# A change to a kernel

A Trainium2 kernel in Tile for eight cores. Each change is traced through the code before it is run; then its result is given, and at the end why.

## The inputs

From the reference program:

~~~python
kernel_name = 'mk_vit_tower_d1_tok_img768_r4_28b017'
~~~

The reference program's inputs, by name, type and shape, before any split over the cores:

~~~text
x: bfloat16 [64, 3, 224, 224]
L0_tok_W: bfloat16 [192, 768]
L0_tok_b: bfloat16 [192]
L0_tok_class_token: bfloat16 [1, 192]
L0_tok_pos_embed: bfloat16 [197, 192]
L0_attn_w_q: bfloat16 [8, 192, 96]
L0_attn_w_k: bfloat16 [8, 192, 96]
L0_attn_w_v: bfloat16 [8, 192, 96]
L0_attn_w_o: bfloat16 [8, 96, 192]
L0_attn_rel_emb: bfloat16 [8, 199, 96, 1]
L0_ffn_qkv_w: bfloat16 [192, 2304]
L0_ffn_qkv_b: bfloat16 [2304]
L0_ffn_q_norm_w: bfloat16 [64]
L0_ffn_q_norm_b: bfloat16 [64]
L0_ffn_k_norm_w: bfloat16 [64]
L0_ffn_k_norm_b: bfloat16 [64]
L0_ffn_wg_w: bfloat16 [192, 10]
L0_ffn_wg0_w: bfloat16 [192, 2]
L0_ffn_wg1_w: bfloat16 [192, 2]
L0_ffn_proj_w: bfloat16 [768, 192]
L0_ffn_proj_b: bfloat16 [192]
~~~

## The kernel

This version passes the check below.

~~~python
import concourse.bass as bass
import concourse.tile as tile
from concourse import mybir
from concourse.masks import make_identity
BF = mybir.dt.bfloat16
F32 = mybir.dt.float32
ACT = mybir.ActivationFunctionType
ALU = mybir.AluOpType
AX = mybir.AxisListType.X
NIMG = 8
NPAIR = 4
NXS = 3
NV1 = 4
NV2 = 3
NRS = 2
SEQ = 197
T = 99
T0 = (0, 98)
KROWS = (98, 99)
D = 192
H1, D1 = 8, 96
H2, D2 = 12, 64
PW = 2 * SEQ
XW = SEQ * 16
PERIOD = 21.0
LN_EPS = 1e-5
GATE_EPS = 1.1920928955078125e-07
def input_shard_spec():
    return {"x": (("core_a", "core_b", "hbm"), None, None, None)}
def kernel(tc, ins, outs):
    nc = tc.nc
    out = outs[0]
    PSUM = bass.MemoryType.PSUM
    with tc.tile_pool(name="const", bufs=1) as cp, \
         tc.tile_pool(name="work", bufs=2) as wp, \
         tc.tile_pool(name="ps", bufs=2, space=PSUM) as psp, \
         tc.tile_pool(name="pm", bufs=4, space=PSUM) as pmp:
        K = Kern(tc, nc, ins, out, cp, wp, psp, pmp)
        K.setup()
        K.run()
class Kern:
    def __init__(self, tc, nc, ins, out, cp, wp, psp, pmp):
        self.tc, self.nc, self.ins, self.out = tc, nc, ins, out
        self.cp, self.wp, self.psp, self.pmp = cp, wp, psp, pmp
        self.la = 0.0
        self.lv = 0.0
        self.lg = 0.0
        self.rings = {"s": (2, []), "m": (4, [])}
    def S(self):
        self.rings["s"][1].append(0.0)
        return self.psp.tile([128, 2, 512], F32, name="ps_s", tag="s")
    def M(self, dt=F32):
        self.rings["m"][1].append(0.0)
        if dt is F32:
            return self.pmp.tile([128, 512], F32, name="ps_m", tag="m")
        return self.pmp.tile([128, 1024], BF, name="ps_mb", tag="m")
    def act(self, out, in_, func, n, **kw):
        self.la += 70 + 0.833 * n
        return self.nc.scalar.activation(out, in_, func, **kw)
    def evac(self, out, in_, n, rate=1.04):
        if self.la + 0.833 * n <= self.lv + rate * n:
            self.act(out, in_, ACT.Copy, n)
        else:
            self.lv += 70 + rate * n
            self.nc.vector.tensor_copy(out, in_)
    def setup(self):
        nc, ins, cp = self.nc, self.ins, self.cp
        nc.scalar.preload_act_table_set("natural_log_exp_and_others")
        wn0 = self.wp.tile([128, 768], BF, name="wn0", tag="P2", bufs=3)
        wn1 = self.wp.tile([64, 768], BF, name="wn1", tag="P2", bufs=3)
        nc.sync.dma_start(out=wn0[:], in_=ins["L0_tok_W"][0:128, :])
        nc.scalar.dma_start(out=wn1[:], in_=ins["L0_tok_W"][128:192, :])
        self.X = []
        for n in range(NXS):
            self.X.append(cp.tile([96, XW], BF, name=f"x{n}"))
        self.load_x(0)
        self.ident = cp.tile([128, 128], BF, name="ident")
        make_identity(nc, self.ident[:])
        for n in range(NXS):
            nc.gpsimd.memset(self.X[n][:, 0:8], 0.0)
        pos = cp.tile([T, 2, D], BF, name="pos")
        brow = cp.tile([T, 2, D], BF, name="brow")
        for t in range(2):
            nc.scalar.dma_start(out=pos[:, t, :], in_=ins["L0_tok_pos_embed"][T0[t]:T0[t] + T, :])
            nc.scalar.dma_start(out=brow[:, t, :], in_=ins["L0_tok_b"][None, :].to_broadcast([T, D]))
        nc.scalar.dma_start(out=brow[0:1, 0, :], in_=ins["L0_tok_class_token"][:, :])
        self.tab = cp.tile([T, 2, D], F32, name="tab")
        nc.vector.tensor_add(self.tab[:], pos[:], brow[:])
        self.load_x(1)
        self.rel = self.wp.tile([100, 2, H1, D1], BF, name="rel", tag="P1", bufs=3)
        nc.scalar.dma_start(out=self.rel[:, 0], in_=ins["L0_attn_rel_emb"][:, 0:100, :, 0].rearrange("h j d -> j h d"))
        nc.scalar.dma_start(out=self.rel[0:99, 1], in_=ins["L0_attn_rel_emb"][:, 100:199, :, 0].rearrange("h j d -> j h d"))
        self.w1 = {}
        for k in "qkv":
            a = cp.tile([96, H1, D1], BF, name=f"w{k}0")
            b = cp.tile([96, H1, D1], BF, name=f"w{k}1")
            src = ins[f"L0_attn_w_{k}"]
            nc.sync.dma_start(out=a[:], in_=src[:, 0:96, :].rearrange("h e d -> e h d"))
            nc.sync.dma_start(out=b[:], in_=src[:, 96:192, :].rearrange("h e d -> e h d"))
            self.w1[k] = (a, b)
        self.wo = cp.tile([128, 6, D], BF, name="wo")
        nc.sync.dma_start(out=self.wo[:], in_=ins["L0_attn_w_o"][:, :, :].rearrange("h d e -> (h d) e").rearrange("(c p) e -> p c e", p=128))
        self.load_x(2)
        W2a = cp.tile([96, 2304], BF, name="w2a")
        W2b = cp.tile([97, 2304], BF, name="w2b")
        nc.sync.dma_start(out=W2a[:], in_=ins["L0_ffn_qkv_w"][0:96, :])
        nc.sync.dma_start(out=W2b[0:96, :], in_=ins["L0_ffn_qkv_w"][96:192, :])
        nc.sync.dma_start(out=W2b[96:97, :], in_=ins["L0_ffn_qkv_b"][None, :])
        ga = cp.tile([96, 14], BF, name="ga")
        gb = cp.tile([97, 14], BF, name="gb")
        nc.gpsimd.memset(gb[:], 0.0)
        for nm, c0, c1 in (("wg1", 0, 2), ("wg0", 2, 4), ("wg", 4, 14)):
            nc.sync.dma_start(out=ga[:, c0:c1], in_=ins[f"L0_ffn_{nm}_w"][0:96, :])
            nc.sync.dma_start(out=gb[0:96, c0:c1], in_=ins[f"L0_ffn_{nm}_w"][96:192, :])
        self.ga, self.gb = ga, gb
        self.W2a, self.W2b = W2a, W2b
        self.wp_ = cp.tile([128, 6, D], BF, name="wproj")
        nc.sync.dma_start(out=self.wp_[:], in_=ins["L0_ffn_proj_w"][:, :].rearrange("(c p) e -> p c e", p=128))
        self.pb = cp.tile([T, D], BF, name="pb")
        nc.sync.dma_start(out=self.pb[:], in_=ins["L0_ffn_proj_b"][None, :].to_broadcast([T, D]))
        nw = cp.tile([128, 3], BF, name="nw")
        for i in range(2):
            for c, nm in enumerate(("q_norm_w", "k_norm_w", "q_norm_b")):
                nc.sync.dma_start(out=nw[64 * i:64 * i + 64, c:c + 1], in_=ins[f"L0_ffn_{nm}"][:, None])
        self.wt = cp.tile([96, 8, D], BF, name="wt")
        wq0 = self.wp.tile([128, 8, 96], BF, name="wq0p", tag="sq")
        wq1 = self.wp.tile([64, 8, 96], BF, name="wq1p", tag="sq")
        nc.scalar.activation(wq0[:].rearrange("p ix (half k) -> p ix half k", half=2), wn0[:].rearrange("p (k half ix) -> p ix half k", half=2, ix=8), ACT.Copy)
        nc.vector.tensor_copy(wq1[:].rearrange("p ix (half k) -> p ix half k", half=2), wn1[:].rearrange("p (k half ix) -> p ix half k", half=2, ix=8))
        for g in range(2):
            ps = self.M(BF)
            for i in range(4):
                ix = 4 * g + i
                for (w, lo, hi) in ((wq0, 0, 128), (wq1, 128, 192)):
                    src = w[:, ix, :]
                    nc.tensor.transpose(ps[0:96, i * D + lo:i * D + hi], src, self.ident[0:hi - lo, 0:hi - lo])
            nc.vector.tensor_copy(self.wt[:, 4 * g:4 * g + 4, :], ps[0:96, 0:4 * D].rearrange("p (i e) -> p i e", e=D))
        self.eps = cp.tile([128, 1], F32, name="eps")
        nc.vector.memset(self.eps[:], LN_EPS)
        self.V1 = []
        self.V2 = []
        for n in range(NV1):
            v = cp.tile([T, 2, H1, 98], BF, name=f"v1_{n}")
            nc.gpsimd.memset(v[:, :, :, 96:97], 1.0)
            self.V1.append(v)
        for n in range(NV2):
            v = cp.tile([T, 2, H2, 66], BF, name=f"v2_{n}")
            nc.gpsimd.memset(v[:, :, :, 64:65], 1.0)
            self.V2.append(v)
        self.nw = nw
        self.Rall = cp.tile([T, NIMG, 2, H1 + H2], F32, name="rall")
        self.recv = [cp.tile([T, 8, 2 * D], BF, name=f"recv{n}") for n in range(NRS)]
    def load_x(self, n):
        nc, x = self.nc, self.ins["x"]
        eng = nc.sync
        for half in range(2):
            st = 16 - 8 * half
            for c in range(3):
                p0 = 48 * half + 16 * c
                eng.dma_start(
                    out=self.X[n % NXS][p0:p0 + 16, st:st + 14 * 224].rearrange("p (y w) -> p y w", w=224),
                    in_=x[n, c].rearrange("(y i) w -> i y w", i=16))
    def setup_bias(self):
        nc, cp = self.nc, self.cp
        es = cp.tile([100, 2, H1], F32, name="es")
        nc.vector.reduce_sum(es[:, 0], self.rel[:, 0], axis=AX)
        nc.vector.reduce_sum(es[0:99, 1], self.rel[0:99, 1], axis=AX)
        idf = cp.tile([100, 100], F32, name="idf")
        make_identity(nc, idf[:])
        ps = self.M()
        nc.tensor.transpose(ps[0:8, 0:100], es[:, 0], idf[:])
        nc.tensor.transpose(ps[0:8, 100:199], es[0:99, 1], idf[0:99, 0:99])
        eb = cp.tile([8, 199], F32, name="eb")
        nc.scalar.activation(eb[:], ps[0:8, 0:199], ACT.Exp)
        rr = cp.tile([8, 394], BF, name="rr")
        nc.vector.tensor_copy(rr[:, 0:97], eb[:, 198:199].to_broadcast([8, 97]))
        nc.vector.tensor_copy(rr[:, 97:296], eb[:, ::-1])
        nc.vector.tensor_copy(rr[:, 296:394], eb[:, 0:1].to_broadcast([8, 98]))
        d1 = nc.dram_tensor("toep_vec", [8, 394], BF)
        d2 = nc.dram_tensor("toep_mat", [8, SEQ, SEQ], BF)
        nc.scalar.dma_start(out=d1[:, :], in_=rr[:])
        nc.scalar.dma_start(out=d2[:, :, :], in_=bass.AP(tensor=d1[:, :].tensor, offset=196, ap=[[394, 8], [-1, SEQ], [1, SEQ]]))
        self.E = cp.tile([T, H1, 2, SEQ], BF, name="E")
        for t in range(2):
            nc.scalar.dma_start(out=self.E[:, :, t, :], in_=d2[:, T0[t]:T0[t] + T, :].rearrange("h k q -> k h q"))
    def setup2(self):
        nc, cp = self.nc, self.cp
        for w, r in ((self.W2a, 96), (self.W2b, 97)):
            v = w[:, 0:1536].rearrange("p (h d) -> p h d", d=64)
            mu = cp.tile([r, 24], F32, name=f"mu{r}")
            nc.vector.reduce_sum(mu[:], v, axis=AX)
            nc.vector.tensor_scalar_mul(mu[:], mu[:], 1.0 / 64)
            nc.vector.tensor_tensor(v, v, mu[:].unsqueeze(2).to_broadcast([r, 24, 64]), ALU.subtract)
        self.Av = cp.tile([128, 1], F32, name="Av")
        self.Bv = cp.tile([128, 1], F32, name="Bv")
        kw = cp.tile([128, 1], F32, name="kw")
        nc.vector.tensor_scalar_mul(kw[:], self.nw[:, 1:2], 0.125)
        nc.vector.tensor_mul(self.Av[:], self.nw[:, 0:1], kw[:])
        nc.vector.tensor_mul(self.Bv[:], self.nw[:, 2:3], kw[:])
        self.selss = cp.tile([128, 3, 32], BF, name="selss")
        nc.gpsimd.memset(self.selss[:], 0.0)
        for s in range(3):
            for i in range(2):
                nc.gpsimd.memset(self.selss[64 * i:64 * i + 64, s, 2 * s + i:2 * s + i + 1], 1.0 / 64)
        i4 = cp.tile([128, 6], BF, name="i4")
        for g in range(4):
            nc.vector.tensor_copy(i4[32 * g:32 * g + 32, :], self.ident[32 * g:32 * g + 32, 32 * g:32 * g + 6])
        self.selb = cp.tile([128, 3, 2, 64], BF, name="selb")
        nc.vector.tensor_copy(self.selb[:], i4[:].rearrange("p (s i) -> p s i", i=2).unsqueeze(3).to_broadcast([128, 3, 2, 64]))
        self.idx = cp.tile([T, 2, 10], F32, name="idx")
        nc.gpsimd.iota(self.idx[:], pattern=[[0, 2], [-1, 10]], base=16, channel_multiplier=0, allow_small_or_imprecise_dtypes=True)
    def ln(self, h, a):
        nc, wp = self.nc, self.wp
        xh = wp.tile([T, 2, D], BF, name=f"xh{a}", bufs=2)
        st = wp.tile([T, 2, 6], F32, name="st", bufs=4)
        mv = wp.tile([T, 2, 2], F32, name="mv", bufs=4)
        rs = wp.tile([T, 2, 1], F32, name="rs", bufs=4)
        for t in range(2):
            nc.vector.bn_stats(st[:, t, :], h[:, t, :])
        for t in range(2):
            nc.vector.bn_aggr(mv[:, t, :], st[:, t, :])
        self.act(rs[:], mv[:, :, 1:2], ACT.Ln, 100, bias=self.eps[0:T, :])
        self.act(rs[:], rs[:], ACT.Exp, 100, scale=-0.5)
        self.lv += 1000
        for t in range(2):
            nc.vector.tensor_scalar(xh[:, t, :], h[:, t, :], mv[:, t, 0:1], rs[:, t, :],
                                    op0=ALU.subtract, op1=ALU.mult)
        return xh
    def xpose(self, xh, ones):
        nc, wp = self.nc, self.wp
        x = wp.tile([97, 2, SEQ], BF, name="xt" + ("b" if ones else "a"), bufs=2)
        if ones:
            nc.gpsimd.memset(x[96:97, 1, :], 1.0)
        ps = self.M(BF)
        for k in range(2):
            for t in range(2):
                r = KROWS[t]
                nc.tensor.transpose(ps[0:96, k * 198 + T0[t]:k * 198 + T0[t] + r], xh[0:r, t, 96 * k:96 * k + 96], self.ident[0:r, 0:r])
        self.lv += 280
        nc.vector.tensor_copy(x[0:96], ps[0:96, 0:396].rearrange("p (i c) -> p i c", c=198)[:, :, 0:SEQ])
        return x[0:96, 0, :], (x[0:97, 1, :] if ones else x[0:96, 1, :])
    def outproj(self, ctxT, w, add, dst):
        nc = self.nc
        po = self.M()
        for t in range(2):
            for c in range(6):
                nc.tensor.matmul(po[0:T, t * D:(t + 1) * D], lhsT=ctxT[:, c, T0[t]:T0[t] + T], rhs=w[:, c, :],
                                 start=c == 0, stop=c == 5)
        self.lv += 465
        nc.vector.tensor_add(dst, po[0:T, 0:2 * D].rearrange("p (t e) -> p t e", e=D), add)
    def ctx_xpose(self, ctx, a):
        nc, wp = self.nc, self.wp
        ctxT = wp.tile([128, 6, SEQ], BF, name=f"ctxT{a}", bufs=1)
        for g in range(2):
            ps = self.M(BF)
            for c in range(3):
                for t in range(2):
                    r = KROWS[t]
                    cc = (3 * g + c) * 128
                    nc.tensor.transpose(ps[:, c * 198 + T0[t]:c * 198 + T0[t] + r], ctx[0:r, t, cc:cc + 128], self.ident[0:r, 0:r])
            self.evac(ctxT[:, 3 * g:3 * g + 3, :], ps[:, 0:594].rearrange("p (c k) -> p c k", k=198)[:, :, 0:SEQ], 591, 0.52)
        return ctxT
    def pre1(self, n):
        nc, wp = self.nc, self.wp
        ps = self.M()
        for t in range(2):
            for ix in range(8):
                a = T0[t] * 16 + ix
                nc.tensor.matmul(ps[0:T, t * D:(t + 1) * D], lhsT=self.X[n % NXS][:, a:a + 16 * (T - 1) + 1:16],
                                 rhs=self.wt[:, ix, :], start=ix == 0, stop=ix == 7)
        h = wp.tile([T, 2, D], F32, name="h", bufs=4)
        self.lv += 465
        nc.vector.tensor_add(h[:], ps[0:T, 0:2 * D].rearrange("p (t e) -> p t e", e=D), self.tab[:])
        self.hs[n] = h
        yield 3072, True
        self.xh[1, n] = self.ln(h, 1)
        if n + NXS < NIMG:
            self.load_x(n + NXS)
        yield 0, True
    def proj1(self, n):
        nc, wp = self.nc, self.wp
        x0, x1 = self.xpose(self.xh.pop((1, n)), False)
        yield 394, True
        qk = wp.tile([D1, H1, 2, SEQ], BF, name="qk1", bufs=3)
        self.qk1[n] = qk
        for hp in range(4):
            ps = self.S()
            for j in range(2):
                h = 2 * hp + j
                for a, k in enumerate("qk"):
                    w0, w1 = self.w1[k]
                    c = slice(a * SEQ, (a + 1) * SEQ)
                    nc.tensor.matmul(ps[0:D1, j, c], lhsT=w0[:, h, :], rhs=x0, start=True, stop=False)
                    nc.tensor.matmul(ps[0:D1, j, c], lhsT=w1[:, h, :], rhs=x1, start=False, stop=True)
            self.evac(qk[:, 2 * hp:2 * hp + 2].rearrange("p h a s -> p h (a s)"), ps[0:D1, :, 0:PW], 788)
            self.mark("qk1", n, hp // 2)
            yield 1576, False
        w0, w1 = self.w1["v"]
        for t in range(2):
            ps = self.S()
            sl = slice(T0[t], T0[t] + T)
            for g in range(2):
                nc.tensor.matmul(ps[0:T, g, 0:384], lhsT=x0[:, sl], rhs=w0[:, 4 * g:4 * g + 4, :], start=True, stop=False)
                nc.tensor.matmul(ps[0:T, g, 0:384], lhsT=x1[:, sl], rhs=w1[:, 4 * g:4 * g + 4, :], start=False, stop=True)
            self.evac(self.V1[n % NV1][:, t, :, 0:96].rearrange("p (g h) d -> p g h d", g=2),
                      ps[0:T, :, 0:384].rearrange("p g (h d) -> p g h d", d=96), 768)
            yield 1536, False
    def scores1(self, n, g):
        nc = self.nc
        qk = self.qk1[n]
        P = self.wp.tile([T, 4, PW], BF, name="P1", bufs=3)
        for j in range(4):
            h = 4 * g + j
            ps = self.M()
            for kt in range(2):
                nc.tensor.matmul(ps[0:T, kt * SEQ:(kt + 1) * SEQ], lhsT=qk[:, h, 1, T0[kt]:T0[kt] + T],
                                 rhs=qk[:, h, 0, :], start=True, stop=True)
            self.act(P[:, j, :], ps[0:T, 0:PW], ACT.Exp, PW, scale=float(D1) ** -0.5)
            if j % 2:
                pp = P[:, j - 1:j + 1, :]
                nc.gpsimd.tensor_tensor(pp, pp, self.E[:, h - 1:h + 1].rearrange("p h t q -> p h (t q)"), ALU.mult)
                self.lg += 1650
            yield 394, False
        self.P[1, n, g] = P
    def values1(self, n, g):
        nc = self.nc
        V, P = self.V1[n % NV1], self.P.pop((1, n, g))
        if g == 0:
            self.ctx[1, n] = self.wp.tile([T, 2, 768], BF, name="ctx1", bufs=2)
        ctx = self.ctx[1, n]
        for qt in range(2):
            po = self.M()
            for j in range(4):
                h = 4 * g + j
                for kt in range(2):
                    r = KROWS[kt]
                    c = kt * SEQ + T0[qt]
                    nc.tensor.matmul(po[0:T, j * 97:(j + 1) * 97], lhsT=P[0:r, j, c:c + T], rhs=V[0:r, kt, h, 0:97],
                                     start=kt == 0, stop=kt == 1)
            pv = po[0:T, 0:388].rearrange("p (h d) -> p h d", d=97)
            r4 = self.Rall[:, n, qt, 4 * g:4 * g + 4]
            nc.vector.reciprocal(r4, pv[:, :, 96])
            self.lv += 600
            nc.vector.tensor_tensor(ctx[:, qt, g * 384:(g + 1) * 384].rearrange("p (h d) -> p h d", d=96),
                                    pv[:, :, 0:96], r4.unsqueeze(2).to_broadcast([T, 4, 96]), ALU.mult)
            yield 776, False
    def finish1(self, n):
        ctxT = self.ctx_xpose(self.ctx.pop((1, n)), 1)
        yield 1182, True
        h = self.wp.tile([T, 2, D], F32, name="h1", bufs=3)
        self.outproj(ctxT, self.wo, self.hs[n][:], h[:])
        self.h1[n] = h
        yield 2304, True
    def gates(self, G):
        nc, wp, e = self.nc, self.wp, self.nc.vector
        m = wp.tile([T, 2, 8], F32, name="gm")
        ex = wp.tile([T, 2, 14], F32, name="gex")
        gt = wp.tile([T, 2, 12], F32, name="gt", bufs=3)
        g22 = G[:, :, 0:4].rearrange("p n (a b) -> p n a b", b=2)
        e.reduce_max(m[:, :, 0:2], g22, axis=AX)
        e.reduce_max(m[:, :, 2:3], G[:, :, 4:14], axis=AX)
        x22 = ex[:, :, 0:4].rearrange("p n (a b) -> p n a b", b=2)
        nc.gpsimd.tensor_tensor(x22, g22, m[:, :, 0:2].unsqueeze(3).to_broadcast([T, 2, 2, 2]), ALU.subtract)
        nc.gpsimd.tensor_tensor(ex[:, :, 4:14], G[:, :, 4:14], m[:, :, 2:3].to_broadcast([T, 2, 10]), ALU.subtract)
        nc.scalar.activation(ex[:], ex[:], ACT.Exp)
        e.reduce_sum(m[:, :, 3:5], x22, axis=AX)
        e.reduce_sum(m[:, :, 5:6], ex[:, :, 4:14], axis=AX)
        e.reciprocal(m[:, :, 3:6], m[:, :, 3:6])
        nc.gpsimd.tensor_tensor(x22, x22, m[:, :, 3:5].unsqueeze(3).to_broadcast([T, 2, 2, 2]), ALU.mult)
        pr = ex[:, :, 4:14]
        nc.gpsimd.tensor_tensor(pr, pr, m[:, :, 5:6].to_broadcast([T, 2, 10]), ALU.mult)
        mk = wp.tile([T, 2, 10], F32, name="gmk")
        mk2 = wp.tile([T, 2, 10], F32, name="gmk2")
        p2 = wp.tile([T, 2, 10], F32, name="gp2")
        for src, dst in ((pr, mk), (p2[:], mk2)):
            e.reduce_max(m[:, :, 6:7], src, axis=AX)
            nc.vector.tensor_tensor(dst[:], src, m[:, :, 6:7].to_broadcast([T, 2, 10]), ALU.is_equal)
            nc.gpsimd.tensor_tensor(dst[:], dst[:], self.idx[:], ALU.mult)
            e.reduce_max(m[:, :, 6:7], dst[:], axis=AX)
            nc.vector.tensor_tensor(dst[:], dst[:], m[:, :, 6:7].to_broadcast([T, 2, 10]), ALU.is_equal)
            if dst is mk:
                e.scalar_tensor_tensor(p2[:], mk[:], -4.0, pr, op0=ALU.mult, op1=ALU.add)
        nc.gpsimd.tensor_tensor(mk[:], mk[:], mk2[:], ALU.add)
        nc.gpsimd.tensor_tensor(pr, pr, mk[:], ALU.mult)
        e.reduce_sum(m[:, :, 7:8], pr, axis=AX)
        e.tensor_scalar_max(m[:, :, 7:8], m[:, :, 7:8], GATE_EPS)
        e.reciprocal(m[:, :, 7:8], m[:, :, 7:8])
        e.scalar_tensor_tensor(gt[:, :, 0:2], ex[:, :, 0:2], 4.0, ex[:, :, 2:3].to_broadcast([T, 2, 2]), op0=ALU.mult, op1=ALU.mult)
        e.scalar_tensor_tensor(m[:, :, 7:8], m[:, :, 7:8], 4.0, ex[:, :, 3:4], op0=ALU.mult, op1=ALU.mult)
        nc.gpsimd.tensor_tensor(gt[:, :, 2:12], pr, m[:, :, 7:8].to_broadcast([T, 2, 10]), ALU.mult)
        return gt
    def pre2(self, n):
        nc, wp = self.nc, self.wp
        h1 = self.h1[n]
        self.xh[2, n] = self.ln(h1, 2)
        hb = wp.tile([T, 2, D], F32, name="h1b", bufs=4)
        nc.gpsimd.tensor_tensor(hb[:], h1[:], self.pb[:].unsqueeze(1).to_broadcast([T, 2, D]), ALU.add)
        self.lg += 900
        self.h1b[n] = hb
        yield 0, True
    def proj2(self, n):
        nc, wp = self.nc, self.wp
        x0, x1 = self.xpose(self.xh.pop((2, n)), True)
        yield 394, True
        qk = wp.tile([128, 3, 4, SEQ], BF, name="qk2", bufs=3)
        self.qk2[n] = qk
        sq = wp.tile([128, 3, 4, SEQ], BF, name="sq", bufs=2)
        self.sq[n] = sq
        for s in range(3):
            ps = self.S()
            for g in range(4):
                c = (4 * s + g) * 128
                dst = ps[:, g // 2, (g % 2) * SEQ:(g % 2 + 1) * SEQ]
                nc.tensor.matmul(dst, lhsT=self.W2a[:, c:c + 128], rhs=x0, start=True, stop=False)
                nc.tensor.matmul(dst, lhsT=self.W2b[:, c:c + 128], rhs=x1, start=False, stop=True)
            src = ps[:, :, 0:PW]
            q = qk[:, s].rearrange("p (b u) t -> p b (u t)", u=2)
            self.evac(q, src, 788)
            if s == 1:
                nc.gpsimd.tensor_tensor(sq[:, s], qk[:, s], qk[:, s], ALU.mult)
                self.lg += 1650
            else:
                self.act(sq[:, s].rearrange("p (b u) t -> p b (u t)", u=2), src, ACT.Square, 788)
            yield 1576, False
        G = wp.tile([T, 2, 14], F32, name="G")
        for t in range(2):
            ps = self.S()
            sl = slice(T0[t], T0[t] + T)
            for g in range(2):
                nc.tensor.matmul(ps[0:T, g, 0:384], lhsT=x0[:, sl], rhs=self.W2a[:, 1536 + 384 * g:1920 + 384 * g], start=True, stop=False)
                nc.tensor.matmul(ps[0:T, g, 0:384], lhsT=x1[:, sl], rhs=self.W2b[:, 1536 + 384 * g:1920 + 384 * g], start=False, stop=True)
            nc.tensor.matmul(ps[0:T, 1, 384:398], lhsT=x0[:, sl], rhs=self.ga[:], start=True, stop=False)
            nc.tensor.matmul(ps[0:T, 1, 384:398], lhsT=x1[:, sl], rhs=self.gb[:], start=False, stop=True)
            self.evac(self.V2[n % NV2][:, t, :, 0:64].rearrange("p (g h) d -> p g h d", g=2),
                      ps[0:T, :, 0:384].rearrange("p g (h d) -> p g h d", d=64), 768)
            nc.vector.tensor_copy(G[:, t, :], ps[0:T, 1, 384:398])
            self.lv += 80
            yield 1564, False
        self.G[n] = G
    def norm2(self, n):
        nc, wp = self.nc, self.wp
        sq, qk = self.sq.pop(n), self.qk2[n]
        ss = self.M()
        for s in range(3):
            for g in range(4):
                nc.tensor.matmul(ss[32 * g:32 * g + 32, 0:SEQ], lhsT=self.selss[:, s, :], rhs=sq[:, s, g, :],
                                 start=s == 0, stop=s == 2)
        lnv = wp.tile([128, SEQ], F32, name="lnv", bufs=2)
        rs = wp.tile([128, SEQ], BF, name="rsq", bufs=2)
        self.act(lnv[:], ss[:, 0:SEQ], ACT.Ln, SEQ, bias=self.eps[:])
        self.act(rs[:], lnv[:], ACT.Exp, SEQ, scale=-0.5)
        yield 591, True
        for ss_ in ((0, 1), (2,)):
            w = len(ss_)
            pa, pb = self.S(), self.S()
            for s in ss_:
                for g in range(4):
                    c = (s % 2) * SEQ
                    nc.tensor.matmul((pa, pb)[g // 2][:, g % 2, c:c + SEQ], lhsT=self.selb[32 * g:32 * g + 32, s].rearrange("p i d -> p (i d)"),
                                     rhs=rs[32 * g:32 * g + 32, :], start=True, stop=True, tile_position=(32 * g, 0))
            for half, pt in ((0, pa), (1, pb)):
                q = qk[:, ss_[0]:ss_[0] + w, 2 * half:2 * half + 2, :].rearrange("p s b t -> p b s t")
                self.lv += 60 + 410 * w
                nc.vector.tensor_tensor(q, pt[:, :, 0:w * SEQ].rearrange("p b (s t) -> p b s t", t=SEQ), q, ALU.mult)
            yield 197 * w * 2, ss_ == (2,)
        qv = qk[:].rearrange("p s g t -> p (s g) t")[:, 0:6, :]
        self.lv += 400
        nc.vector.tensor_scalar(qv, qv, self.Av[:], self.Bv[:], op0=ALU.mult, op1=ALU.add)
        self.mark("qk2", n, 0)
        yield 0, True
        self.gt[n] = self.gates(self.G.pop(n))
        self.lv += 1500
        self.lg += 1500
        yield 0, True
    def scores2(self, n, g):
        nc = self.nc
        qk = self.qk2[n][:].rearrange("p s g t -> p (s g) t")
        P = self.wp.tile([T, 6 * PW + 32], BF, name="P2", bufs=3)
        nc.gpsimd.memset(P[:, 6 * PW:], 0.0)
        for hp in range(3):
            j = 3 * g + hp
            ps = (self.M(), self.M())
            for kt in range(2):
                for u in range(2):
                    nc.tensor.matmul(ps[u][0:T, kt * SEQ:(kt + 1) * SEQ], lhsT=qk[64 * u:64 * u + 64, 6 + j, T0[kt]:T0[kt] + T],
                                     rhs=qk[64 * u:64 * u + 64, j, :], start=True, stop=True)
            for u in range(2):
                c = (2 * hp + u) * PW
                self.act(P[:, c:c + PW], ps[u][0:T, 0:PW], ACT.Exp, PW)
            yield 394, False
        self.P[2, n, g] = P
    def values2(self, n, g):
        nc, wp = self.nc, self.wp
        V, P, gt = self.V2[n % NV2], self.P.pop((2, n, g)), self.gt[n]
        if g == 0:
            self.ctx[2, n] = wp.tile([T, 2, 768], BF, name="ctx2", bufs=2)
        ctx = self.ctx[2, n]
        for qt in range(2):
            po = self.M()
            for j in range(6):
                h = 6 * g + j
                for kt in range(2):
                    r = KROWS[kt]
                    c = j * PW + kt * SEQ + T0[qt]
                    nc.tensor.matmul(po[:, j * 65:(j + 1) * 65], lhsT=P[0:r, c:c + 128], rhs=V[0:r, kt, h, 0:65],
                                     start=kt == 0, stop=kt == 1)
            pv = po[0:T, 0:390].rearrange("p (h d) -> p h d", d=65)
            r6 = self.Rall[:, n, qt, 8 + 6 * g:14 + 6 * g]
            nc.vector.reciprocal(r6, pv[:, :, 64])
            f6 = wp.tile([T, 6], F32, name="f6", bufs=4)
            nc.vector.tensor_mul(f6[:], r6, gt[:, qt, 6 * g:6 * g + 6])
            self.lv += 700
            nc.vector.tensor_tensor(ctx[:, qt, g * 384:(g + 1) * 384].rearrange("p (h d) -> p h d", d=64),
                                    pv[:, :, 0:64], f6[:].unsqueeze(2).to_broadcast([T, 6, 64]), ALU.mult)
            yield 780, False
    def finish2(self, n):
        ctxT = self.ctx_xpose(self.ctx.pop((2, n)), 2)
        yield 1182, True
        ob = self.wp.tile([T, 2, D], BF, name="ob", bufs=2)
        self.outproj(ctxT, self.wp_, self.h1b[n][:], ob[:])
        self.send(n, ob)
        yield 2304, True
    def send(self, n, ob):
        nc, tc = self.nc, self.tc
        rv = self.recv[n % NRS][:]
        with tc.collective(replica_groups=[list(range(8))], shared_outs=[rv], sems=1) as cc:
            cc.remote_dma_broadcast_einops(rv, ob[:].rearrange("p t e -> p (t e)"), remote_sem=cc.sems[0], repeat="R p f -> S p R f")
            cc.wait_inc(cc.sems[0], 16, acquire=[rv])
        o = self.out.rearrange("(r n) s e -> n s r e", n=NIMG)[n]
        for t in range(2):
            r = KROWS[t]
            nc.sync.dma_start(out=o[T0[t]:T0[t] + r], in_=rv[0:r, :, t * D:(t + 1) * D])
    def mark(self, *key):
        self.marks.append(key)
    def run(self):
        self.hs, self.h1, self.h1b, self.qk1, self.qk2, self.gt = {}, {}, {}, {}, {}, {}
        self.P, self.ctx, self.xh, self.sq, self.G = {}, {}, {}, {}, {}
        self.marks = []
        done = {}
        self.done = done
        I = range(NIMG)
        U = [(n, g) for n in I for g in range(2)]
        def unit(u, d):
            u = 2 * u[0] + u[1] - d
            return (u // 2, u % 2)
        kinds = {
            "pre1": (-14, "m", [(n,) for n in I], self.pre1, lambda n: [("fin1", n - 4), ("proj1", n - 2)]),
            "proj1": (0, "s", [(n,) for n in I], self.proj1,
                      lambda n: [("pre1", n), ("sc1", n - 3, 1), ("va1", n - NV1, 1)]),
            "sc1": (8, "m", U, self.scores1, lambda n, g: [("qk1", n, g), ("va1",) + unit((n, g), 3)]),
            "va1": (11, "m", U, self.values1, lambda n, g: [("proj1", n), ("sc1", n, g), ("fin1", n - 2)]),
            "fin1": (21, "m", [(n,) for n in I], self.finish1, lambda n: [("va1", n, 1), ("pre2", n - 3)]),
            "pre2": (24, "m", [(n,) for n in I], self.pre2, lambda n: [("fin1", n), ("fin2", n - 4), ("proj2", n - 2)]),
            "proj2": (28, "s", [(n,) for n in I], self.proj2,
                      lambda n: [("pre2", n), ("sc2", n - 3, 1), ("va2", n - NV2, 1), ("norm2", n - 2)]),
            "norm2": (36, "s", [(n,) for n in I], self.norm2, lambda n: [("proj2", n), ("va2", n - 3, 1)]),
            "sc2": (42, "m", U, self.scores2, lambda n, g: [("qk2", n, 0), ("va2",) + unit((n, g), 3)]),
            "va2": (45, "m", U, self.values2, lambda n, g: [("sc2", n, g), ("norm2", n), ("fin2", n - 2)]),
            "fin2": (55, "m", [(n,) for n in I], self.finish2, lambda n: [("va2", n, 1)]),
        }
        live = {k: [0, None, 0.0, 0] for k in kinds}
        tpe = 0.0
        clk = {"a": 0.0, "v": 0.0, "g": 0.0}
        first = {"setup_bias": False, "setup2": False}
        while True:
            cand = []
            for k, (t0, ring, items, gen, deps) in kinds.items():
                st = live[k]
                if st[0] >= len(items):
                    continue
                it = items[st[0]]
                if st[1] is None:
                    ds = [d for d in deps(*it) if d[1] >= 0]
                    if any(d not in done for d in ds):
                        continue
                    ready = max([done[d] for d in ds], default=0.0)
                else:
                    ready = st[2]
                nb, rel = self.rings[ring]
                if len(rel) >= nb:
                    ready = max(ready, rel[-nb])
                sub = it[1] * 4.0 if len(it) > 1 else 0.0
                cand.append((max(ready, tpe + 30.0), t0 + PERIOD * it[0] + sub + 0.5 * st[3], k, it))
            if not cand:
                break
            start, _, k, it = min(cand)
            if k == "sc1" and not first["setup_bias"]:
                first["setup_bias"] = True
                self.setup_bias()
            if k == "proj2" and not first["setup2"]:
                first["setup2"] = True
                self.setup2()
            st = live[k]
            if st[1] is None:
                st[1] = kinds[k][3](*it)
            before = (self.la, self.lv, self.lg)
            n0 = {r: len(v[1]) for r, v in self.rings.items()}
            res = next(st[1], None)
            if res is None:
                done[(k,) + it] = max(st[2], st[4] if len(st) > 4 else 0.0)
                live[k] = [st[0] + 1, None, 0.0, 0]
                continue
            cols, wait = res
            if cols:
                start = max(start, tpe)
                tpe = start + cols * 0.53
            end = start + cols * 0.53
            for e, b, a in zip("avg", before, (self.la, self.lv, self.lg)):
                if a > b:
                    clk[e] = end = max(clk[e], end + 130) + (a - b)
            for r, (nb, rel) in self.rings.items():
                for i in range(n0[r], len(rel)):
                    rel[i] = end
            for m in self.marks:
                done[m] = end
            self.marks.clear()
            st[2] = end if wait else start
            st[3] += 1
            st[4:] = [max(end, st[4] if len(st) > 4 else 0.0)]
        assert all(live[k][0] == len(kinds[k][2]) for k in kinds)
~~~

## The check

Each version is built for the chip and then run in the instruction-level simulator with its race detector on. The run must end, and the outputs must be finite and agree with the reference within bounds. A version can fail by a data race, a semaphore race, a deadlock, NaN or inf, wrong values, a read of memory that it has not written, or a refusal by the build. The simulator fills memory that was never written with NaN and refuses most reads of bytes that still belong to an earlier tile. Tile gives a tile its slot at its first write; tiles of one tag take their slots in the order in which the code first writes them, while other ready work may be reordered; a deadlock over slots is found when the kernel is built.

## Change 1, to the kernel above

~~~diff
--- before.py
+++ after.py
@@ -608,9 +608,13 @@
             for e, b, a in zip("avg", before, (self.la, self.lv, self.lg)):
                 if a > b:
                     clk[e] = end = max(clk[e], end + 130) + (a - b)
+                    if e == "v":
+                        free = end
+                elif e == "v":
+                    free = end
             for r, (nb, rel) in self.rings.items():
                 for i in range(n0[r], len(rel)):
-                    rel[i] = end
+                    rel[i] = free
             for m in self.marks:
                 done[m] = end
             self.marks.clear()
~~~

### Trace

1. The diff has one hunk, inside `run()`. In the loop `for e, b, a in zip("avg", before, (self.la, self.lv, self.lg))` a new local `free` is set to `end` after the "v" iteration, whether or not the vector load grew. In the ring loop `rel[i] = end` becomes `rel[i] = free`. No tile, bank, semaphore, tag, shape or instruction operand is named. The lists touched are `self.rings["s"][1]` and `self.rings["m"][1]`, which hold modelled release times.

2. Is `free` always bound before use? `zip("avg", ...)` yields "a", "v", "g" on every pass. On "v" with `a > b`, `free = end` runs in the inner `if`. On "v" without growth, `elif e == "v"` runs. Thus `free` is assigned each time, before the ring loop. For "a" with growth the inner `if` is false and nothing happens. No stale value or NameError arises.

3. What value differs? `end` after "g" can exceed `free` only when `self.lg` grew in that step. Steps that grow `lg`: `scores1` with odd j (+1650), `proj2` with s == 1 (+1650), `pre2` (+900), and the last step of `norm2` (+1500). Of these, `pre2` and the last `norm2` step allocate no PSUM tile, so `rel` gains nothing there. The change therefore bites for `scores1` odd j (ring "m") and `proj2` s == 1 (ring "s"). In both, the GpSimd instruction reads SBUF only: `P`, `self.E`, and `qk[:, s]`. The PSUM tile's last reader is the Exp on ScalarE or the `evac`. The model thus becomes more accurate about release.

4. Where do these values go? `ready = max(ready, rel[-nb])` feeds `cand`, and `min(cand)` picks the next generator step. The trace order of steps changes. Real semaphores and slot waits come from Tile, which does not read `rel`. So the question is whether some new order can break a slot or a data order.

5. Data order between steps: `done` and `self.marks` still use `end`, and `st[2]` still uses `end` or `start`. Each dependency requires the key to be in `done`, which is set only after the step was traced. For `("qk1", n, g)` the mark is set when hp // 2 == g; hp = 0 marks g 0 early, before hp = 1 is traced. With hp = 0 marked, could `sc1` (n,0) read heads 2 and 3 before they are traced? `scores1` at j = 2 needs h = 2, written by hp = 1.

6. Following that: after hp 0, `done[("qk1", n, 0)] = end`; `sc1` becomes a candidate with ready at that end. `proj1` yields `False`, so its next step has `st[2] = start`, restrained by the "s" ring's `rel[-2]`. For `sc1` to overtake, j = 0 and 1 must be chosen and then j = 2 before hp = 1. Tie priority is by start time first. The mark time is the evacuation end of hp 0, while hp 1 needs only the ring release two S tiles back, normally earlier than that end. Both `proj1` steps allocate in "s", whose release under the change is equal or earlier, from `proj2` s == 1. Earlier "s" release makes hp 1 earlier, which widens the margin. The earlier "m" release makes the later `sc1` j steps earlier, but j = 0 still starts no sooner than the mark.

7. Could hp 1 be later than the mark? Its `rel[-2]` is the release of the S tile before hp 0's, whose end is normally at or below hp 0's end because `clk` for each evacuating engine is monotone, though the two engines' clocks can differ. If the earlier tile sits behind a long vector queue, hp 0 may end sooner on ScalarE. Then `sc1` j = 0, j = 1 would take about 2 × 209 ns of PE plus the ring, with j = 2 needed too. `evac` picks the lighter engine by `la` and `lv`, so the gap is limited. The hazard exists in the passing code, and the change reduces the GpSimd part of such "s" delays.

8. Slot order: P1 has bufs=3; `sc1` (u) requires `va1` (u-3) done. qk1 has bufs=3; `proj1` requires `("sc1", n-3, 1)`. V1: `va1` n-4. h bufs=4: `fin1` n-4. xha/xhb bufs=2: `proj1` n-2, `proj2` n-2. h1 bufs=3: `pre2` n-3. h1b bufs=4: `fin2` n-4. qk2: `sc2` n-3. sq bufs=2: `norm2` n-2. gt bufs=3: `va2` n-3. ctx: `fin1`/`fin2` n-2. G has bufs=2 and its tile is written in `proj2` n, gated by `norm2` n-2. Every reuse is gated by tracing of the last reader, independent of times.

9. Setup order: could `sc1` or `proj2` run before `setup_bias` or `setup2`? The `first` tests sit at selection and fire before the generator's first step. `rel` tiles tagged "P1" and `wn` tiles tagged "P2": `setup_bias` reads `self.rel` before the first `sc1` allocates P1. `wq0`, `wq1` in "sq" are consumed in `setup`. PSUM: `setup_bias` appends to "m" before `n0` is taken, leaving 0.0 as before. The PSUM pools remain 4 + 4 banks.

10. PSUM within a step: `scores2` takes two M tiles and `norm2` two S tiles, both read before further tiles of that tag are traced in the same step. Generators yield only after the evacuation is traced, so no step interleaving leaves an unread PSUM tile.

11. The change reorders tracing. The riskiest new access is `scores1` reading `qk[:, h]` of heads from an hp not yet traced; `self.mark("qk1", n, hp // 2)` opens at the mark, and `ready = max(ready, rel[-nb])` with earlier releases keeps hp 1 ahead. Forecast: a pass.

Verdict before the run: it passes the check (chance of passing: 87 in 100).

### Result

The version read memory that it had not written, or went out of bounds.

~~~text
concourse.bass_interp.WorkerFailure: Worker process crashed during simulation: 1 (exit code 1), 2 (exit code 1), 3 (exit code 1), 4 (exit code 1), 5 (exit code 1), 6 (exit code 1), 7 (exit code 1), 8 (exit code 1)
Worker 1 raised RuntimeError: Attempt to read data for sbuf tensor qk1_743 (id: 93) accessed memory that's uninitialized
(The other workers' errors are in this exception's `raised`, and on stderr.)
~~~

## Trying a fix

Step 5 names the fault that steps 6 and 7 discount: `hp // 2` marks a pair of head groups after its first. The uninitialized tile `qk1_743` matches `scores1` reading unevacuated heads after earlier `free` releases. The mark must follow the odd `hp`; timing cannot guarantee that, for either `g`.

~~~diff
--- before.py
+++ after.py
@@ -294,5 +294,6 @@
                     nc.tensor.matmul(ps[0:D1, j, c], lhsT=w1[:, h, :], rhs=x1, start=False, stop=True)
             self.evac(qk[:, 2 * hp:2 * hp + 2].rearrange("p h a s -> p h (a s)"), ps[0:D1, :, 0:PW], 788)
-            self.mark("qk1", n, hp // 2)
+            if hp % 2:
+                self.mark("qk1", n, hp // 2)
             yield 1576, False
         w0, w1 = self.w1["v"]
~~~

The key for `g` = 0 now appears after heads 0 to 3, and that for `g` = 1 after heads 4 to 7, so no release time can expose an unwritten head. `proj1` needs no score of its own image, so no dependency cycle forms. Tile counts and space stay unchanged. The remaining risk is a slot or race fault hidden by the early failure in the new order; the `done` gates make that unlikely. Chance of passing: 90 in 100.

The patched version passed the check.

The run confirms that the guarded mark closes the uninitialized read and that the new order passes; the patched version was not run on a chip. It cures the fault and keeps every line of change 1. It gives up one trace order: scores of a group's first two heads can no longer be traced before its second pair is projected. Both groups share the mended line, and no other mark needs mending.

## Why change 1 failed

The rule comes from the code. `scores1` needs four heads, `h = 4 * g + j`, but its dependency tests only that the mark is in `done`. Tile derives dependencies from traced order, so a matmul traced before the write of its `qk` bytes gets no wait on it.

The passing kernel has the same mark line and was protected only by the scheduler's modelled times and its order among ties. A chip would be harmed, though this was not run there: the emitted order reads heads before their projection is written, giving wrong scores.

The trace in hindsight. Step 5 found the early mark, but steps 6 and 7 argued it away. Step 6 claimed "which widens the margin". It noted that the earlier "m" release brings later j steps forward, yet it rested on j = 0 alone, although j = 2 is the step that must not overtake. Step 3 had found that the change shortens "m" releases from odd j, the ring that paces `scores1`. The "s" ring that paces `proj1` gains only from `proj2` s == 1.

`scores1` also yields `False`, so `st[2] = start`, and beyond `tpe + 30.0`, which binds every candidate, only `rel[-4]` held it back. Step 7 was right that "The hazard exists in the passing code", but its "so the gap is limited" treated a timing margin as a closure and left out the earlier "m" releases. Step 11 then said the change "keeps hp 1 ahead", which no line enforces. Groups with hp = 2 and 3 were not followed. The printed scheduler is deterministic and could have been stepped with these numbers.

Step 8 also misnames tiles: the buffers gated there are `xh1` and `xh2`; `xta` and `xtb` belong to `xpose`.

To carry over. When a change alters modelled times that choose trace order, check that each readiness mark is set only after every write its reader needs has been traced. A mark set after the first of two writes is guarded by timing alone, and the change may remove that guard.
